# A change to a kernel

A Trainium2 kernel in raw Bass. Each change is traced through the code before it is run; then its result is given, and at the end why.

## The inputs

From the reference program:

~~~python
kernel_name = 'mk_gnn_preln_d2_gnn_r8_0fe3b5'
~~~

The reference program's inputs, by name, type and shape:

~~~text
x: float32 [6250, 64]
src: int32 [200000]
dst: int32 [200000]
edge_attr_64: float32 [200000, 64]
edge_weight: float32 [200000]
L0_gnn_W: float32 [64, 64]
L0_gnn_b: float32 [64]
L1_gnn_W_msg: float32 [128, 64]
L1_gnn_b_msg: float32 [64]
L1_gnn_W_upd: float32 [64, 64]
L1_gnn_b_upd: float32 [64]
L1_gnn_eps: float32 [1]
~~~

## The kernel

This version passes the check below. Parts that the changes do not touch are left out, as marked.

~~~python
import concourse.bass as bass
from concourse import mybir
from contextlib import ExitStack
def two_layer_gnn(
    nc: bass.Bass,
    x: bass.AP,
    src: bass.AP,
    dst: bass.AP,
    edge_attr: bass.AP,
    edge_weight: bass.AP,
    W0: bass.AP,
    b0: bass.AP,
    W_msg: bass.AP,
    b_msg: bass.AP,
    W_upd: bass.AP,
    b_upd: bass.AP,
    eps: bass.AP,
    out: bass.AP,
):
    fp32 = mybir.dt.float32
    i32 = mybir.dt.int32
    u16 = mybir.dt.uint16
# ... lines 23 to 25 left out
    ALU = mybir.AluOpType
    ACT = mybir.ActivationFunctionType
    AX = mybir.AxisListType
    N, D = x.shape
    E = src.shape[0]
    P = 128
    NB = -(-N // P)
    FULL = N // P
    TAIL = N - FULL * P
    KB = 7
    UNITS = NB // KB
    assert UNITS * KB == NB and FULL == NB - 1 and TAIL > 0
    KD = KB * D
    FIRST = UNITS // 2 + 1
    J = 8
    G = P * J
    SLOTS = 4
    NG = -(-E // G)
    NG = -(-NG // SLOTS) * SLOTS
    BODIES = NG // SLOTS
    LAST = NG - 1
    assert (NG - 1) * G < E <= NG * G
    TWICE = NG * G - E
    assert TWICE % J == 0
    WIN = 72
    MAXW = -(-N // WIN)
    DA = D + 1
    HALF = (P, NG - P)
    ROWS2 = (HALF[1] - 1) // 16 * 16
    LN_EPS = 1e-5
    DEG_EPS = 1e-6
    JG = J - 1
    EXTRA = ((1, 1), (1, 1))
    YS = 2
    TWOS = BODIES // 2
    assert BODIES % 2 == 1 and not EXTRA[0][YS // 2] == 0
    JP = [[JG - (s % 2 == 1 and EXTRA[layer][s // 2]) for s in range(SLOTS)] for layer in range(2)]
    JPY = [JP[0], [JP[0][s] - (s == YS) for s in range(SLOTS)]]
    GATHERED = [TWOS * (JPY[0][s] + JPY[1][s]) + JPY[0][s] for s in range(SLOTS)]
    SPLIT = 3
    PAIRS = NG // 2
    PE2 = 2 * P
    PE3 = 3 * P
    h0_table = nc.dram_tensor("h0_table", (N, D), fp32, kind="Internal").ap()
    p1_table = nc.dram_tensor("p1_table", (N, D), fp32, kind="Internal").ap()
    last_src = nc.dram_tensor("last_src", (2, KB, NG, P), i16, kind="Internal").ap()
    QB = (KB + 1) // 2
    BANK = 512
    assert QB * P == BANK and KB * DA <= BANK
    CONSTS = 7
    ctx = ExitStack()
    with ctx:
        def sb(name, shape, dt=fp32):
            return ctx.enter_context(nc.sbuf_tensor(name, shape, dt))
        def sem(name):
            return ctx.enter_context(nc.semaphore(name))
# ... lines 82 to 90 left out
        eps_sb = sb("eps_sb", [P, 1])
        scale1 = sb("scale1", [P, 1])
        node_f = sb("node_f", [P, UNITS])
        parts = sb("parts", [P, NB, SPLIT * D], bf16)
# ... lines 95 to 100 left out
        def prep(flat, n):
            return flat[:, n * 2 * G:(n + 1) * 2 * G].rearrange("p (h e) -> p h e", h=2)
# ... lines 103 to 129 left out
        room = sb("room", [P, 4 * J * D])
        pre = room[:, 0:2 * J * D].rearrange("p (i e) -> p i e", i=2)
        msg = room[:, 2 * J * D:].rearrange("p (i e) -> p i e", i=2)
        hT = room[:, 0:2 * BANK].rearrange("p (i q e) -> p i q e", i=2, q=QB)
        dw = sb("dw", [P, SLOTS, 2, J])
        onehot = sb("onehot", [P, 2, J, WIN])
# ... lines 136 to 147 left out
        ps = ctx.enter_context(nc.psum_tensor("ps", [P, 8, 512], fp32))
# ... lines 149 to 153 left out
        psN = [ps[:, 1 + i, 0:KD] for i in range(2)]
        psH = [ps[:, 5 + i, :].rearrange("p (q e) -> p q e", q=QB) for i in range(2)]
        psP = [ps[:, 7 * i, 0:KD] for i in range(2)]
        psS = ps[:, 7, :]
# ... lines 158 to 188 left out
        s_x1 = sem("x1_ready")
        s_ht = sem("h1_transposed")
        s_htc = sem("h1_T_copied")
        s_seed = sem("sums_seeded")
        s_scale = sem("scale_ready")
        s_cleared = sem("weight_sums_cleared")
        s_last = sem("last_sources_ready")
        s_lastw = sem("last_sources_written")
        s_bc = [[sem(f"src_broadcast{n}_{i}") for i in range(2)] for n in range(2)]
        s_pick = [sem("pick0_ready"), sem("pick1_ready")]
        s_picked = [sem("picked0"), sem("picked1")]
        s_prow = [sem("picked_rows0_ready"), sem("picked_rows1_ready")]
        s_xpicked = [sem("extra0_picked"), sem("extra1_picked")]
        s_xrow = [sem("extra0_rows_ready"), sem("extra1_rows_ready")]
        s_bcy = sem("src_y_broadcast")
        s_ypick = sem("pick_y_ready")
        s_ypicked = sem("y_picked")
        s_yrow = sem("y_rows_ready")
        s_hi = [sem("high_part0"), sem("high_part1")]
        s_rest = [sem("rest_part0"), sem("rest_part1")]
        s_mid = [sem("middle_part0"), sem("middle_part1")]
        s_parts = [sem("parts0_ready"), sem("parts1_ready")]
        s_tab = sem("table1_multiplied")
        s_tabc = sem("table1_copied")
        s_idx = [sem(f"idx_ready{s}") for s in range(SLOTS)]
        s_gat = [sem(f"gathered{s}") for s in range(SLOTS)]
# ... lines 215 to 237 left out
        def width(layer, i):
            return PE3 if EXTRA[layer][i] else PE2
        def extras(layer, b, i):
            return b * sum(EXTRA[layer]) + sum(EXTRA[layer][0:i + 1])
        def unit(t, u):
            return t[:, u * KB:(u + 1) * KB, :]
        def nodes(u):
            return sums_sb[0:D, u * KB * P:(u + 1) * KB * P].rearrange("f (n p) -> f n p", p=P)
        def block_nodes(n):
            return sums_sb[:, n * P:(n + 1) * P]
        @block.sync
        def _(sp):
            for one in (*s_used, *s_prow, s_yrow):
                sp.sem_inc(one, 1)
            for one in (s_msg, *s_acc):
                sp.sem_inc(one, 2)
            sp.sem_inc(s_done, SLOTS)
            def blocks(table, lo, hi):
                return table[lo * P:hi * P, :].rearrange("(n p) d -> p n d", p=P)
            def load_edges(to, a, loaded):
                sp.dma_start(to[:, 0, :], a[0:P * G].rearrange("(r e) -> r e", e=G)).then_inc(loaded, 16)
                sp.dma_start(to[0:ROWS2, 1, :],
                             a[P * G:(P + ROWS2) * G].rearrange("(r e) -> r e", e=G)).then_inc(loaded, 16)
                sp.dma_start(to[ROWS2:HALF[1] - 1, 1, :],
                             a[(P + ROWS2) * G:LAST * G].rearrange("(r e) -> r e", e=G)).then_inc(loaded, 16)
                sp.dma_start(to[HALF[1] - 1:HALF[1], 1, :],
                             a[E - G:E].rearrange("(r e) -> r e", e=G)).then_inc(loaded, 16)
            def load_x(u):
                if u < UNITS - 1:
                    sp.dma_start(unit(x_sb, u), blocks(x, u * KB, (u + 1) * KB)).then_inc(s_x[u], 16)
                else:
                    sp.dma_start(x_sb[:, u * KB:FULL, :], blocks(x, u * KB, FULL)).then_inc(s_x[u], 16)
                    sp.dma_start(x_sb[0:TAIL, FULL, :], x[FULL * P:N, :]).then_inc(s_x[u], 16)
            for u in range(UNITS - 1):
                load_x(u)
            sp.wait_ge(s_pad, 1)
            load_x(UNITS - 1)
            load_edges(src_raw, src, s_src)
            load_edges(dst_raw, dst, s_dst)
            load_edges(w_raw, edge_weight, s_wt)
            def store(table, u, done):
                if u < UNITS - 1:
                    sp.dma_start(blocks(table, u * KB, (u + 1) * KB), unit(h_sb, u)).then_inc(done, 16)
                else:
                    sp.dma_start(blocks(table, u * KB, FULL), h_sb[:, u * KB:FULL, :]).then_inc(done, 16)
                    sp.dma_start(table[FULL * P:N, :], h_sb[0:TAIL, FULL, :]).then_inc(done, 16)
            def load_bc(layer, q, i):
                v = last_src[1].rearrange("k g e -> k (g e)")[:, bass.ds(q * PE2, PE2)].rearrange(
                    "(a k) n -> a k n", a=1)
                sp.dma_start(src_bc[:, i, :, 0:PE2], v.to_broadcast([P, KB, PE2])).then_inc(s_bc[layer][i], 16)
                if EXTRA[layer][i]:
                    v = last_src[0].rearrange("k g e -> k (g e)")[:, bass.ds(q * PE2 + P, P)].rearrange(
                        "(a k) n -> a k n", a=1)
                    sp.dma_start(src_bc[:, i, :, PE2:PE3], v.to_broadcast([P, KB, P])).then_inc(s_bc[layer][i], 16)
# ... lines 292 to 314 left out
            def load_ea(g, s):
                at = E - G if isinstance(g, int) and g == LAST else g * G
                v = edge_attr[bass.ds(at, G), :].rearrange("(p j) d -> p (j d)", j=J)
                sp.dma_start(ea[:, s, :], v).then_inc(s_ea[s], 16)
            for s in range(SLOTS):
                load_ea(s, s)
            def next_bc(layer, b, s):
                sp.wait_ge(s_pick[layer], 2 * b + (s // 2 + 2))
                load_bc(layer, 2 * b + (s // 2 + 3), (s // 2 + 1) % 2)
            def load_y(c):
                v = last_src[0].rearrange("k g e -> k (g e)")[:, bass.ds((c * (2 * SLOTS) + (SLOTS + YS)) * P, P)]
                sp.dma_start(src_y[:, :, 0:P], v.rearrange("(a k) n -> a k n", a=1).to_broadcast([P, KB, P])
                             ).then_inc(s_bcy, 16)
            sp.wait_ge(s_pick[0], 1)
            load_bc(0, 2, 0)
            sp.wait_ge(s_tabw[0], (UNITS + 1) * 16)
            sp.wait_ge(s_parts[0], UNITS)
            load_y(0)
            with sp.Fori(0, TWOS - 1) as c:
                for s in (0, 2):
                    next_bc(0, c * 2, s)
                next_bc(0, c * 2 + 1, 0)
                sp.wait_ge(s_ypick, c + 1)
                load_y(c + 1)
                next_bc(0, c * 2 + 1, 2)
            for s in (0, 2):
                next_bc(0, BODIES - 3, s)
            next_bc(0, BODIES - 2, 0)
            sp.wait_ge(s_pick[0], PAIRS)
            for i in range(2):
                load_bc(1, i, i)
            sp.wait_ge(s_pad, 2)
            for u in range(UNITS):
                load_x(u)
            sp.wait_ge(s_pick[1], 1)
            load_bc(1, 2, 0)
            for u in range(UNITS):
                sp.wait_ge(s_tabc, u + 1)
                store(p1_table, u, s_tabw[1])
            with sp.Fori(0, BODIES - 2) as b:
                for s in range(SLOTS):
                    sp.wait_ge(s_et, b * SLOTS + (s + 1))
                    load_ea((b + 1) * SLOTS + s, s)
                    if s % 2 == 0:
                        next_bc(1, b, s)
            for s in range(SLOTS):
                sp.wait_ge(s_et, (BODIES - 2) * SLOTS + s + 1)
                load_ea((BODIES - 1) * SLOTS + s, s)
                if s == 0:
                    next_bc(1, BODIES - 2, 0)
            for u in range(UNITS):
                sp.wait_ge(s_fin, u + 1)
                store(out, u, s_out)
            sp.wait_ge(s_out, (UNITS + 1) * 16)
        @block.gpsimd
        def _(pool):
            nc.gpsimd.memset(ident[:, :], 0.0).then_inc(s_identf, 1)
            pool.wait_ge(s_identf, 1)
            nc.gpsimd.affine_select(out=ident[:, :], in_=ident[:, :], compare_op=ALU.not_equal, fill=1.0,
                                    base=0, pattern=[[-1, P]], channel_multiplier=1).then_inc(s_const, 1)
# ... lines 375 to 385 left out
            for layer, table in ((0, h0_table), (1, p1_table)):
                if layer == 1:
                    pool.wait_ge(s_agg, UNITS)
                    nc.gpsimd.memset(sums_sb[D:DA, :], 0.0).then_inc(s_cleared, 1)
                pool.wait_ge(s_tabw[layer], (UNITS + 1) * 16)
                def gathers(turn, tiles):
                    for s in range(SLOTS):
                        pool.wait_ge(s_const, CONSTS)
                        pool.wait_ge(s_idx[s], turn)
                        pool.wait_ge(s_used[s], turn)
                        if s == 0:
                            pool.sem_inc(s_passed, 1)
                        for j in range(tiles[s]):
                            nc.gpsimd.indirect_dma_start(
                                out=rows[:, s, j, 0:D], out_offset=None, in_=table[:, :],
                                in_offset=bass.IndirectOffsetOnAxis(ap=idx[:, s, j:j + 1].bitcast(u32), axis=0),
                            ).then_inc(s_gat[s], 16)
                if layer == 0:
                    with pool.Fori(0, TWOS) as c:
                        for odd in range(2):
                            gathers(pool.snap(c * 2 + (odd + 1)), JPY[odd])
# ... lines 407 to 412 left out
        def _(act):
            def copy_dw(layer, g, slot):
                if layer == 0:
                    nc.scalar.copy(dw[:, slot, 1, :].unsqueeze(2), w_tab[:, :, bass.ds(g, 1)])
                nc.scalar.copy(dw[:, slot, 0, :].unsqueeze(2), dst_tab[:, :, bass.ds(g, 1)]).then_inc(s_dw[layer], 1)
            def copy_idx(g, s):
                nc.scalar.copy(idx[:, s, :].unsqueeze(2), src_tab[:, :, bass.ds(g, 1)]).then_inc(s_idx[s], 1)
            def square(layer, u):
                act.wait_ge(s_sub[layer], u + 1)
                if u >= 2:
                    act.wait_ge(s_var[layer], u - 1)
                nc.scalar.activation(sq[:, u % 2, :, :], unit(h_sb, u), ACT.Square).then_inc(s_sq[layer], 1)
            def root(layer, u):
                at = slice(u * KB, (u + 1) * KB)
                act.wait_ge(s_var[layer], u + 1)
                nc.scalar.activation(ln_m[:, 2, at], ln_m[:, 1, at], ACT.Sqrt, bias=ln_eps[:, 0:1],
                                     scale=1.0 / D).then_inc(s_std[layer], 1)
            def high(layer, u):
                nc.scalar.copy(unit(parts, u)[:, :, 0:D], unit(h_sb, u)).then_inc(s_hi[layer], 1)
            def middle(layer, u):
                act.wait_ge(s_rest[layer], u + 1)
                nc.scalar.copy(unit(parts, u)[:, :, D:2 * D], sq[:, u % 2, :, :]).then_inc(s_mid[layer], 1)
            def take(first, to, done):
                for half in range(2):
                    r = HALF[half]
                    act.wait_ge(s_tr, first + half + 1)
                    for m in range(2):
                        last = nc.scalar.copy(
                            to[:, 4 * m:4 * m + 4, half * P:half * P + r],
                            psR[half][:, m, :].rearrange("p (j g) -> p j g", g=P)[:, :, 0:r])
                    last.then_inc(done, 1)
            for u in range(UNITS + 1):
                if u < UNITS:
                    square(0, u)
                if u:
                    root(0, u - 1)
            take(0, src_tab, s_srct)
            act.wait_ge(s_srct, 2)
            for s in range(SLOTS):
                copy_idx(s, s)
            for half in range(2):
                r = HALF[half]
                v = src_f[0:r, half, :].rearrange("r (p j) -> r j p", j=J)[:, JG - 1:J, :]
                for k in range(KB):
                    last = nc.scalar.activation(src_last[0:r, half, :, k, :], v, ACT.Copy, bias=-float(k * P))
            last.then_inc(s_last, 1)
            act.wait_ge(s_h[0], UNITS)
            for u in range(UNITS):
                high(0, u)
            take(2, dst_tab, s_dwt)
            for u in range(UNITS):
                middle(0, u)
            take(4, w_tab, s_dwt)
            act.wait_ge(s_tables, 1)
# ... lines 467 to 469 left out
            def hot(layer, b, s):
                act.wait_ge(s_dw[layer], b * SLOTS + (s + 1))
                act.wait_ge(s_done, b * SLOTS + (layer * NG + s + 1))
                for j in range(J):
                    last = nc.scalar.activation(hots[s][:, j, :], iota[:, :], ACT.Abs, scale=-1.0,
                                                bias=dw[:, s, 0, j:j + 1])
                last.then_inc(s_dist[layer], 1)
                act.wait_ge(s_dist[layer], b * SLOTS + (s + 1))
                nc.scalar.activation(hots[s], hots[s], ACT.Relu, scale=-1.0,
                                     bias=1.0).then_inc(s_oh[layer], 1)
            act.wait_ge(s_zero, 1)
            act.wait_ge(s_tabw[0], (UNITS + 1) * 16)
            act.wait_ge(s_parts[0], UNITS)
            def first(c, odd, last_body):
                b = c * 2 + odd
                for s in range(SLOTS):
                    g = b * SLOTS + s
                    hot(0, b, s)
                    act.wait_ge(s_gat[s], c * (16 * (JPY[0][s] + JPY[1][s])) + 16 * (JPY[0][s] + odd * JPY[1][s]))
                    if last_body:
                        copy_idx(s, s)
                    else:
                        copy_idx((b + 1) * SLOTS + s, s)
                    act.wait_ge(s_dw[0], g + 1)
                    act.wait_ge(s_prow[0], g + 2)
                    if s % 2 and EXTRA[0][s // 2]:
                        act.wait_ge(s_xrow[0], extras(0, b, s // 2))
                    if odd and s == YS:
                        act.wait_ge(s_yrow, c + 2)
                    for j in range(J):
                        last = nc.scalar.activation(wrows[s][:, j, :], rows[:, s, j, :], ACT.Copy,
                                                    scale=dw[:, s, 1, j:j + 1])
                    last.then_inc(s_used[s], 1)
                    act.wait_ge(s_done, g + 3)
                    if last_body and s >= 2:
                        copy_dw(1, s - 2, s - 2)
                    else:
                        copy_dw(0, g + 2, (s + 2) % SLOTS)
            with act.Fori(0, TWOS) as c:
                for odd in range(2):
                    first(c, odd, False)
            first(TWOS, 0, True)
            act.wait_ge(s_scale, 1)
            for u in range(UNITS + 3):
                if u >= 3:
                    v = u - 3
                    act.wait_ge(s_ht, v + 1)
                    if v >= 2:
                        act.wait_ge(s_tab, v - 1)
                    nc.scalar.copy(hT[:, v % 2, 0:QB - 1, :], psH[v % 2][:, 0:QB - 1, :])
                    nc.scalar.copy(hT[0:D, v % 2, QB - 1, :], psH[v % 2][0:D, QB - 1, :]).then_inc(s_htc, 1)
                if u < UNITS:
                    square(1, u)
                if 1 <= u <= UNITS:
                    root(1, u - 1)
                if u >= 3:
                    act.wait_ge(s_htc, v + 1)
                    nc.scalar.activation(nodes(v)[:, 0:KB:2, :], hT[0:D, v % 2, :, :], ACT.Copy,
                                         scale=scale1[0:D, 0:1])
                    nc.scalar.activation(nodes(v)[:, 1:KB:2, :], hT[D:P, v % 2, 0:QB - 1, :], ACT.Copy,
                                         scale=scale1[D:P, 0:1]).then_inc(s_seed, 1)
            act.wait_ge(s_picked[0], NG)
            for u in range(UNITS):
                act.wait_ge(s_tabc, u + 1)
                high(1, u)
                if u:
                    middle(1, u - 1)
            middle(1, UNITS - 1)
            def message(b, s):
                act.wait_ge(s_et, b * SLOTS + (s + 1))
                nc.scalar.copy(eT[:, :], psT[:, :]).then_inc(s_etc, 1)
                hot(1, b, s)
                act.wait_ge(s_used[s], b + (1 + BODIES + 1))
                nc.scalar.activation(msgs[s], pre[:, s % 2, :], ACT.Gelu_apprx_tanh).then_inc(s_msg, 1)
            act.wait_ge(s_tabw[1], (UNITS + 1) * 16)
            act.wait_ge(s_parts[1], UNITS)
            with act.Fori(0, BODIES - 1) as b:
                for s in range(SLOTS):
                    message(b, s)
                    act.wait_ge(s_done, b * SLOTS + (NG + s + 3))
                    copy_dw(1, b * SLOTS + (s + 2), (s + 2) % SLOTS)
                    copy_idx((b + 1) * SLOTS + s, s)
            for s in range(SLOTS):
                message(BODIES - 1, s)
                if s < 2:
                    act.wait_ge(s_done, 2 * NG - SLOTS + s + 3)
                    copy_dw(1, NG - SLOTS + s + 2, s + 2)
            for u in range(UNITS):
                act.wait_ge(s_fin_b, u + 1)
                nc.scalar.activation(unit(h_sb, u), unit(h_sb, u), ACT.Gelu_apprx_tanh).then_inc(s_fin_g, 1)
        @block.tensor
        def _(pe):
            pe.wait_ge(s_const, CONSTS)
            def turn(a, half, to):
                r = HALF[half]
                v = a[0:r, half, :].rearrange("r (p j) -> r j p", j=J)
                for j in range(J):
                    last = nc.tensor.transpose(to[:, j // 4, (j % 4) * P:(j % 4) * P + r],
                                               v[:, j, :], ident[0:r, 0:r])
                last.then_inc(s_tr, 1)
# ... lines 570 to 573 left out
            for half in range(2):
                r = HALF[half]
                for q in range(2):
                    last = nc.tensor.transpose(psS[0:1, q * 256 + half * P:q * 256 + half * P + r],
                                               stat[0:r, half, q * 3:q * 3 + 1], ident[0:r, 0:r])
            last.then_inc(s_stat_t, 1)
            pe.wait_ge(s_dstf, 1)
            pe.wait_ge(s_srct, 1)
            turn(dst_f, 0, psR[0])
            pe.wait_ge(s_srct, 2)
            turn(dst_f, 1, psR[1])
            pe.wait_ge(s_rowf, 1)
            nc.tensor.matmul(psS[:, 0:NG], ones_row[:, :], row_f[:, 0, :],
                             start=True, stop=True).then_inc(s_base_ps, 1)
            pe.wait_ge(s_wt, 64)
            for half in range(2):
                pe.wait_ge(s_dwt, half + 1)
                turn(w_raw, half, psR[half])
            def gather(layer, b, s, shift):
                g = b * SLOTS + (s + shift)
                pair = 2 * b + (s + shift) // 2
                at = (s + shift) % 2 * P
                pe.wait_ge(s_pick[layer], pair + 1)
                if shift:
                    pe.wait_ge(s_prow[layer], g)
                for n in range(NB):
                    last = nc.tensor.matmul(psG[(s + shift) % 2], pick[layer][(s + shift) // 2 % 2][:, n, at:at + P],
                                            parts[:, n, :], start=(n == 0), stop=(n == NB - 1))
                last.then_inc(s_picked[layer], 1)
            def extra(layer, i, half):
                for n in range(half * NB // 2, (half + 1) * NB // 2):
                    last = nc.tensor.matmul(psX, pick[layer][i][:, n, PE2:PE3], parts[:, n, :],
                                            start=(n == 0), stop=(n == NB - 1))
                return last
            def next_gathers(layer, b, s):
                i = (s + 1) // 2 % 2
                if s % 2:
                    gather(layer, b, s, 1)
                    if EXTRA[layer][i]:
                        pe.wait_ge(s_xrow[layer], extras(layer, b + (s + 1) // SLOTS, i) - 1)
                        extra(layer, i, 0)
                else:
                    if EXTRA[layer][i]:
                        extra(layer, i, 1).then_inc(s_xpicked[layer], 1)
                    gather(layer, b, s, 1)
            def gather_y(c):
                pe.wait_ge(s_ypick, c + 1)
                pe.wait_ge(s_yrow, c + 1)
                for n in range(NB):
                    last = nc.tensor.matmul(psY, pick_y[:, n, :], parts[:, n, :], start=(n == 0), stop=(n == NB - 1))
                last.then_inc(s_ypicked, 1)
            def product(layer, s, lhs, width, sets, done):
                for j in range(J):
                    at = j % sets * width
                    last = nc.tensor.matmul(psW[s % 2][at:at + width, :], lhs(j), hots[s][:, j, :],
                                            start=(j < sets), stop=(j >= J - sets))
                last.then_inc(done[layer], 1)
            def window(layer, b, s, lhs, width, sets):
                pe.wait_ge(s_oh[layer], b * SLOTS + (s + 1))
                pe.wait_ge(s_acc[layer], b * SLOTS + (s + 1))
                product(layer, s, lhs, width, sets, s_win)
            def more_flags(b):
                return pe.value_load(row_i[0:1, bass.ds(b * SLOTS, 1), 3], min_val=0, max_val=2 ** SLOTS - 1)
            def more_windows(layer, b, s, lhs, width, sets, more):
                g = b * SLOTS + s
                with pe.If((more & (1 << s)) > 0):
                    count = pe.value_load(row_i[0:1, bass.ds(g, 1), 1], min_val=1, max_val=MAXW)
                    before = pe.value_load(row_i[0:1, bass.ds(g, 1), 2], min_val=0, max_val=MAXW * NG)
                    with pe.Fori(0, count - 1) as i:
                        pe.wait_ge(s_more_oh[layer], before + i + 1)
                        product(layer, s, lhs, width, sets, s_more_win)
            idle = ident[:, :].bitcast(bf16)
            def busy(n):
                for _ in range(n):
                    nc.tensor.matmul(psG[0], idle[:, 0:P], idle[:, 0:SPLIT * D], start=True, stop=True)
            pe.wait_ge(s_parts[0], UNITS)
            pe.wait_ge(s_dwt, 4)
            gather(0, 0, 0, 0)
            if EXTRA[0][0]:
                extra(0, 0, 0)
            pe.wait_ge(s_tables, 1)
            def first(c, odd, last_body):
                b = c * 2 + odd
                for s in range(SLOTS):
                    if not (last_body and s == SLOTS - 1):
                        next_gathers(0, b, s)
                    if odd and s == YS - 2:
                        gather_y(c)
                    if s == 0:
                        more = more_flags(b)
                    if last_body and s == SLOTS - 1:
                        pe.wait_ge(s_prow[0], NG)
                        busy(28)
                    if s % 2:
                        for r in (s - 1, s):
                            pe.wait_ge(s_used[r], b + 2)
                            window(0, b, r, lambda j, r=r: wrows[r][:, j, :], DA, 1)
                        for r in (s - 1, s):
                            more_windows(0, b, r, lambda j, r=r: wrows[r][:, j, :], DA, 1, more)
            with nc.Fori(0, TWOS, engines=(mybir.EngineType.PE,), hint_back_edge=True) as c:
                for odd in range(2):
                    first(c, odd, False)
            first(TWOS, 0, True)
            pe.wait_ge(s_done, NG + SLOTS)
            pe.wait_ge(s_acc[0], NG + 2)
            pe.wait_ge(s_w, 16 * 11)
            def sums_product(u, rows_of, W, width, to):
                for k in range(KB):
                    last = nc.tensor.matmul(to[:, k * width:(k + 1) * width], block_nodes(u * KB + k)[0:rows_of, :], W,
                                            start=True, stop=True)
                return last
            for u in range(UNITS + 4):
                if u < UNITS:
                    if u >= 2:
                        pe.wait_ge(s_x1, u - 1)
                    sums_product(u, DA, W0_sb[:, :], DA, psU[u % 2]).then_inc(s_agg, 1)
                busy(16)
                if 3 <= u < UNITS + 3:
                    v = u - 3
                    pe.wait_ge(s_h[1], v + 1)
                    if v >= 2:
                        pe.wait_ge(s_htc, v - 1)
                    for q in range(QB):
                        w = min(2, KB - 2 * q) * D
                        last = nc.tensor.transpose(psH[v % 2][0:w, q, :],
                                                   unit(h_sb, v)[:, 2 * q:min(2 * q + 2, KB), :].rearrange(
                                                       "p n d -> p (n d)"), ident[:, :])
                    last.then_inc(s_ht, 1)
                if u >= 4:
                    v = u - 4
                    pe.wait_ge(s_htc, v + 1)
                    if v >= 2:
                        pe.wait_ge(s_tabc, v - 1)
                    for q in range(QB):
                        w = min(2, KB - 2 * q) * D
                        last = nc.tensor.matmul(psP[v % 2][:, q * P:q * P + w], hT[0:w, v % 2, q, :],
                                                W1a_sb[0:w, 0:w], start=True, stop=True)
                    last.then_inc(s_tab, 1)
            def edge_transpose(b, s, shift):
                slot = (s + shift) % SLOTS
                g = b * SLOTS + (s + shift)
                pe.wait_ge(s_ea[slot], (b + (s + shift) // SLOTS + 1) * 16)
                if shift:
                    pe.wait_ge(s_etc, g)
                for q in range(J // 2):
                    last = nc.tensor.transpose(psT[:, q * P:(q + 1) * P], ea[:, slot, q * P:(q + 1) * P],
                                               ident[:, :])
                last.then_inc(s_et, 1)
            def edge_product(b, s, shift):
                g = b * SLOTS + (s + shift)
                pe.wait_ge(s_etc, g + 1)
                if shift:
                    pe.wait_ge(s_used[s], b + (1 + BODIES + 1))
                for q in range(J // 2):
                    last = nc.tensor.matmul(psM[:, q * P:(q + 1) * P], eT[:, q * P:(q + 1) * P],
                                            W1b_sb[:, :], start=True, stop=True)
                last.then_inc(s_em, 1)
            pe.wait_ge(s_tabc, UNITS)
            edge_transpose(0, 0, 0)
            pe.wait_ge(s_parts[1], UNITS)
            gather(1, 0, 0, 0)
            if EXTRA[1][0]:
                extra(1, 0, 0)
            edge_product(0, 0, 0)
            def second(b, last_body):
                for s in range(SLOTS):
                    if not (last_body and s == SLOTS - 1):
                        edge_transpose(b, s, 1)
                        if last_body and s == 1:
                            gather(1, b, s, 1)
                        elif not (last_body and s == 2):
                            next_gathers(1, b, s)
                    last_group = last_body and s == SLOTS - 1
                    if last_group:
                        pe.wait_ge(s_prow[1], NG)
                        busy(28)
                    if s % 2:
                        pe.wait_ge(s_msg, b * SLOTS + (s + 1 + 2))
                        for r in (s - 1, s):
                            window(1, b, r, lambda j, r=r: msgs[r][:, j * D:(j + 1) * D], D, 2)
                    if not last_group:
                        edge_product(b, s, 1)
                    if s == 0:
                        more = more_flags(b)
                    if s % 2:
                        for r in (s - 1, s):
# ... lines 760 to 765 left out
            for u in range(UNITS):
                if u >= 2:
                    pe.wait_ge(s_fin_b, u - 1)
                sums_product(u, P, Wu_sb[:, :], D, psN[u % 2]).then_inc(s_fin_mm, 1)
                busy(5)
        @block.vector
        def _(dve):
            at = [0, 0]
            def meta(ins):
                at[0] += 1
                ins.then_inc(s_dvm, 1)
                dve.wait_ge(s_dvm, at[0])
            def step(ins):
                at[1] += 1
                ins.then_inc(s_ln, 1)
                dve.wait_ge(s_ln, at[1])
# ... lines 782 to 788 left out
            def m(q, u):
                return ln_m[:, q, u * KB:(u + 1) * KB]
            def mb(q, u):
                return m(q, u).unsqueeze(2).to_broadcast([P, KB, D])
            def centre(layer, u):
                step(nc.vector.tensor_reduce(m(0, u), unit(x_sb, u), AX.X, ALU.add))
                nc.vector.scalar_tensor_tensor(out=unit(h_sb, u), in0=mb(0, u), scalar=-1.0 / D,
                                               in1=unit(x_sb, u), op0=ALU.mult,
                                               op1=ALU.add).then_inc(s_sub[layer], 1)
            def variance(layer, u):
                dve.wait_ge(s_sq[layer], u + 1)
                nc.vector.tensor_reduce(m(1, u), sq[:, u % 2, :, :], AX.X, ALU.add).then_inc(s_var[layer], 1)
            def normed(layer, u):
                dve.wait_ge(s_std[layer], u + 1)
                step(nc.vector.reciprocal(m(3, u), m(2, u)))
                nc.vector.scalar_tensor_tensor(out=unit(h_sb, u), in0=unit(h_sb, u), scalar=0.0,
                                               in1=mb(3, u), op0=ALU.max, op1=ALU.mult).then_inc(s_h[layer], 1)
            def rest(layer, u):
                dve.wait_ge(s_hi[layer], u + 1)
                if u >= 2:
                    dve.wait_ge(s_parts[layer], u - 1)
                nc.vector.tensor_tensor(sq[:, u % 2, :, :], unit(h_sb, u), unit(parts, u)[:, :, 0:D],
                                        ALU.subtract).then_inc(s_rest[layer], 1)
            def low(layer, u):
                dve.wait_ge(s_mid[layer], u + 1)
                nc.vector.tensor_tensor(unit(parts, u)[:, :, 2 * D:3 * D], sq[:, u % 2, :, :],
                                        unit(parts, u)[:, :, D:2 * D], ALU.subtract).then_inc(s_parts[layer], 1)
            for u in range(UNITS + 2):
                if u < UNITS:
# ... lines 818 to 856 left out
            meta(nc.vector.tensor_copy(row_i[:, :, 3], row_f[:, 2, :]))
            rest(0, 0)
            rest(0, 1)
            dve.wait_ge(s_base_ps, 1)
            meta(nc.vector.tensor_copy(base_bc[:, :], psS[:, 0:NG]))
# ... lines 862 to 865 left out
            def onehots(layer, slot, done):
                nc.vector.tensor_tensor(hots[slot], iota[:, :].unsqueeze(1).to_broadcast([P, J, WIN]),
                                        dw[:, slot, 0, :].unsqueeze(2).to_broadcast([P, J, WIN]),
                                        ALU.is_equal).then_inc(done, 1)
            def sources(layer, i, turn):
                dve.wait_ge(s_bc[layer][i], turn * (32 if width(layer, i) == PE3 else 16))
            def pick_half(layer, i, half):
                w = width(layer, i)
                for c in range(0, FIRST) if half == 0 else range(FIRST, UNITS):
                    last = nc.vector.tensor_scalar(pick[layer][i][:, c * KB:(c + 1) * KB, :], src_bc[:, i, :, 0:w],
                                                   node_f[:, c:c + 1], None, ALU.is_equal)
                if half == 1:
                    last.then_inc(s_pick[layer], 1)
                return last
            def next_pick(layer, b, s):
                if s % 2:
                    dve.wait_ge(s_picked[layer], b * SLOTS + (s + 1))
                    dve.wait_ge(s_pick[layer], 2 * b + (s + 3) // 2)
                    sources(layer, (s + 3) // 2 % 2, b + ((s + 3) // 4 + 1))
                    pick_half(layer, (s + 3) // 2 % 2, 0)
                else:
                    pick_half(layer, (s // 2 + 1) % 2, 1)
            def second_pick(layer):
                dve.wait_ge(s_pick[layer], 1)
                sources(layer, 1, 1)
                pick_half(layer, 1, 0)
            def picked_rows(layer, b, s, shift):
                slot = (s + shift) % SLOTS
                dve.wait_ge(s_picked[layer], b * SLOTS + (s + shift + 1))
                nc.vector.tensor_reduce(rows[:, slot, JG, 0:D], psG[slot % 2].rearrange("p (q d) -> p d q", q=SPLIT),
                                        AX.X, ALU.add).then_inc(s_prow[layer], 1)
            def extra_rows(layer, b, s):
                dve.wait_ge(s_xpicked[layer], extras(layer, b, s // 2))
                nc.vector.tensor_reduce(rows[:, s + 1, JG - 1, 0:D], psX.rearrange("p (q d) -> p d q", q=SPLIT),
                                        AX.X, ALU.add).then_inc(s_xrow[layer], 1)
            def pick_y_part(c, lo, hi):
                if lo == 0:
                    dve.wait_ge(s_bcy, c * 16 + 16)
                for k in range(lo, hi):
                    last = nc.vector.tensor_scalar(pick_y[:, k * KB:(k + 1) * KB, :], src_y[:, :, 0:P],
                                                   node_f[:, k:k + 1], None, ALU.is_equal)
                if hi == UNITS:
                    last.then_inc(s_ypick, 1)
            def y_rows(c):
                dve.wait_ge(s_ypicked, c + 1)
                nc.vector.tensor_reduce(rows[:, YS, JG - 1, 0:D], psY.rearrange("p (q d) -> p d q", q=SPLIT),
                                        AX.X, ALU.add).then_inc(s_yrow, 1)
            def more_flags(b):
                return dve.value_load(row_i[0:1, bass.ds(b * SLOTS, 1), 3], min_val=0, max_val=2 ** SLOTS - 1)
            def base_of(b, s):
                return dve.value_load(row_i[0:1, bass.ds(b * SLOTS + s, 1), 0], min_val=0, max_val=N - 1)
# ... lines 917 to 941 left out
            for u in range(UNITS):
                low(0, u)
                if u + 2 < UNITS:
                    rest(0, u + 2)
            dve.wait_ge(s_tr, 6)
            sources(0, 0, 1)
# ... lines 948 to 951 left out
            picked_rows(0, 0, 0, 0)
            def first(c, odd, last_body):
                b = c * 2 + odd
                for s in range(SLOTS):
                    if not last_body or s == 0:
                        next_pick(0, b, s)
                    if s == 0:
                        more = more_flags(b)
                    if last_body and s == 0:
                        nc.vector.memset(x_sb[:, FULL, :], 0.0).then_inc(s_pad, 1)
                    if s % 2 == 0:
                        base0 = base_of(b, s)
                    else:
                        base1 = base_of(b, s)
                    if last_body and s == 2:
                        pick_half(1, 0, 1)
                    if not (last_body and s == SLOTS - 1):
                        if s % 2 == 0 and EXTRA[0][s // 2]:
                            extra_rows(0, b, s)
                        picked_rows(0, b, s, 1)
                    if odd and s == YS - 1:
                        y_rows(c)
                    if not odd and not last_body and s % 2:
                        pick_y_part(c, s // 2 * (UNITS // 2), UNITS // 2 if s == 1 else UNITS)
                    if last_body and s == 1:
                        dve.wait_ge(s_picked[0], NG - 2)
                        dve.wait_ge(s_pick[0], PAIRS)
                        sources(1, 0, 1)
                        pick_half(1, 0, 0)
                    if s % 2:
                        sums(0, b, s - 1, DA, base0, more)
                        sums(0, b, s, DA, base1, more)
            with dve.Fori(0, TWOS) as c:
                for odd in range(2):
                    first(c, odd, False)
            first(TWOS, 0, True)
            def residual(u):
                dve.wait_ge(s_agg, u + 1)
                dve.wait_ge(s_x[u], 64 if u == UNITS - 1 else 32)
                agg = psU[u % 2].rearrange("p (n f) -> p n f", f=DA)
                step(nc.vector.tensor_scalar_add(deg[:, 0, :], agg[:, :, D], DEG_EPS))
                step(nc.vector.reciprocal(deg[:, 1, :], deg[:, 0, :]))
                step(nc.vector.tensor_tensor(unit(h_sb, u), agg[:, :, 0:D],
                                             deg[:, 1, :].unsqueeze(2).to_broadcast([P, KB, D]), ALU.mult))
                nc.vector.scalar_tensor_tensor(out=unit(x_sb, u), in0=unit(h_sb, u), scalar=0.0, in1=unit(x_sb, u),
                                               op0=ALU.max, op1=ALU.add).then_inc(s_x1, 1)
                dve.wait_ge(s_x1, u + 1)
            def table_rows(u):
                dve.wait_ge(s_tab, u + 1)
                nc.vector.tensor_tensor(unit(h_sb, u), psP[u % 2].rearrange("p (n d) -> p n d", d=D),
                                        bm_bc[:, :].unsqueeze(1).to_broadcast([P, KB, D]), ALU.add).then_inc(s_tabc, 1)
            dve.wait_ge(s_w, 16 * 11)
            nc.vector.tensor_scalar_add(scale1[:, :], eps_sb[:, :], 1.0).then_inc(s_scale, 1)
            dve.wait_ge(s_scale, 1)
            for u in range(UNITS + 4):
                if u < UNITS:
                    residual(u)
                    centre(1, u)
                if 2 <= u < UNITS + 2:
                    normed(1, u - 2)
                if 1 <= u <= UNITS:
                    variance(1, u - 1)
                if u >= 4:
                    table_rows(u - 4)
            dve.wait_ge(s_seed, UNITS)
            dve.wait_ge(s_cleared, 1)
            rest(1, 0)
            for u in range(UNITS):
                if u + 1 < UNITS:
                    rest(1, u + 1)
                low(1, u)
            dve.wait_ge(s_picked[0], NG)
            second_pick(1)
            def message_sum(b, s, shift, whole=False):
                slot = (s + shift) % SLOTS
                g = b * SLOTS + (s + shift)
                dve.wait_ge(s_em, g + 1)
                dve.wait_ge(s_gat[slot], 16 * GATHERED[slot]
                            + (b + (s + shift) // SLOTS + 1) * (16 * JP[1][slot]) + whole * 16 * (J - JP[1][slot]))
                if not whole:
                    dve.wait_ge(s_prow[1], g + 2)
                    if slot % 2 and EXTRA[1][slot // 2]:
                        dve.wait_ge(s_xrow[1], extras(1, b, slot // 2))
                dve.wait_ge(s_msg, g + 1)
                nc.vector.tensor_tensor(pre[:, slot % 2, :].rearrange("p (j d) -> p j d", d=D),
                                        psM.rearrange("p (j d) -> p j d", d=D), rows[:, slot, :, 0:D],
                                        ALU.add).then_inc(s_used[slot], 1)
            picked_rows(1, 0, 0, 0)
            message_sum(0, 0, 0)
            def second(b, last_body):
                for s in range(SLOTS):
                    if not last_body or s == 0:
                        next_pick(1, b, s)
                    if s == 0:
                        more = more_flags(b)
                    if s % 2 == 0:
                        even = base_of(b, s)
                    else:
                        odd = base_of(b, s)
                    if not (last_body and s == SLOTS - 1):
                        whole = last_body and s == 2
                        if s % 2 == 0 and EXTRA[1][s // 2] and not whole:
                            extra_rows(1, b, s)
                        if not whole:
                            picked_rows(1, b, s, 1)
                        message_sum(b, s, 1, whole)
# ... lines 1058 to 1073 left out
_INS = ["x", "src", "dst", "edge_attr_64", "edge_weight", "L0_gnn_W", "L0_gnn_b", "L1_gnn_W_msg",
        "L1_gnn_b_msg", "L1_gnn_W_upd", "L1_gnn_b_upd", "L1_gnn_eps"]
_OUTS = [((6250, 64), "float32")]
def kernel(**inputs):
# ... lines 1078 to 1083 left out
    for name in _INS:
        a = _np.ascontiguousarray(inputs[name])
        arrays[f"in_{name}_dram"] = a
        args.append(nc.dram_tensor(f"in_{name}_dram", a.shape, _mybir.dt.from_np(a.dtype), kind="ExternalInput").ap())
    for i, (shape, dtype) in enumerate(_OUTS):
        dt = _mybir.dt.from_np(_np.dtype(dtype))
        args.append(nc.dram_tensor(f"out_{i}_dram", shape, dt, kind="ExternalOutput").ap())
# ... lines 1091 to 1095 left out
~~~

## The check

Each version is built for the chip and then run in the instruction-level simulator with its race detector on. The run must end, and the outputs must be finite and agree with the reference within bounds. A version can fail by a data race, a semaphore race, a deadlock, NaN or inf, wrong values, a read of memory that it has not written, or a refusal by the build. The simulator fills memory that was never written with NaN and refuses most reads of bytes that still belong to an earlier tile. The race detector takes semaphore waits and drains, with what follows from them, as order. Queue order serves between TensorE's matmuls and transposes, except in the row-tile case below; on another engine it does not order a compute instruction's write after an earlier compute instruction's read, whatever the distance. It also counts as data races, when nothing orders them, two engines on one PSUM bank and 32-partition quadrant, reads included; two matmuls from different row tiles of one tiling mode into one bank and quadrant; and two Pool instructions in which different Q7 cores both read or both write the same 16 partitions, the cores being counted from each operand's start partition. A wait on an engine's compute instruction covers its earlier compute instructions. Most reads of SBUF or PSUM bytes last written under another tensor's name are refused, padding included.

## Change 1, to the kernel above

~~~diff
--- before.py
+++ after.py
@@ -340,12 +340,14 @@
             for s in (0, 2):
                 next_bc(0, BODIES - 3, s)
             next_bc(0, BODIES - 2, 0)
+            sp.wait_ge(s_ypicked, TWOS)
+            for u in range(UNITS - 1):
+                load_x(u)
             sp.wait_ge(s_pick[0], PAIRS)
             for i in range(2):
                 load_bc(1, i, i)
             sp.wait_ge(s_pad, 2)
-            for u in range(UNITS):
-                load_x(u)
+            load_x(UNITS - 1)
             sp.wait_ge(s_pick[1], 1)
             load_bc(1, 2, 0)
             for u in range(UNITS):
@@ -510,31 +512,48 @@
                     first(c, odd, False)
             first(TWOS, 0, True)
             act.wait_ge(s_scale, 1)
-            for u in range(UNITS + 3):
+            def copy_hT(v):
+                act.wait_ge(s_ht, v + 1)
+                if v >= 2:
+                    act.wait_ge(s_tab, v - 1)
+                    act.wait_ge(s_seed, v - 1)
+                nc.scalar.copy(hT[:, v % 2, 0:QB - 1, :], psH[v % 2][:, 0:QB - 1, :])
+                nc.scalar.copy(hT[0:D, v % 2, QB - 1, :], psH[v % 2][0:D, QB - 1, :]).then_inc(s_htc, 1)
+            def seed(v):
+                act.wait_ge(s_htc, v + 1)
+                nc.scalar.activation(nodes(v)[:, 0:KB:2, :], hT[0:D, v % 2, :, :], ACT.Copy,
+                                     scale=scale1[0:D, 0:1])
+                nc.scalar.activation(nodes(v)[:, 1:KB:2, :], hT[D:P, v % 2, 0:QB - 1, :], ACT.Copy,
+                                     scale=scale1[D:P, 0:1]).then_inc(s_seed, 1)
+            def high_of(u):
+                act.wait_ge(s_tabc, u + 1)
+                high(1, u)
+            act.wait_ge(s_picked[0], NG)
+            for u in range(UNITS):
                 if u >= 3:
-                    v = u - 3
-                    act.wait_ge(s_ht, v + 1)
-                    if v >= 2:
-                        act.wait_ge(s_tab, v - 1)
-                    nc.scalar.copy(hT[:, v % 2, 0:QB - 1, :], psH[v % 2][:, 0:QB - 1, :])
-                    nc.scalar.copy(hT[0:D, v % 2, QB - 1, :], psH[v % 2][0:D, QB - 1, :]).then_inc(s_htc, 1)
-                if u < UNITS:
-                    square(1, u)
-                if 1 <= u <= UNITS:
+                    copy_hT(u - 3)
+                if u >= UNITS - 2:
+                    high_of(u - (UNITS - 2))
+                square(1, u)
+                if u:
                     root(1, u - 1)
                 if u >= 3:
-                    act.wait_ge(s_htc, v + 1)
-                    nc.scalar.activation(nodes(v)[:, 0:KB:2, :], hT[0:D, v % 2, :, :], ACT.Copy,
-                                         scale=scale1[0:D, 0:1])
-                    nc.scalar.activation(nodes(v)[:, 1:KB:2, :], hT[D:P, v % 2, 0:QB - 1, :], ACT.Copy,
-                                         scale=scale1[D:P, 0:1]).then_inc(s_seed, 1)
-            act.wait_ge(s_picked[0], NG)
-            for u in range(UNITS):
-                act.wait_ge(s_tabc, u + 1)
-                high(1, u)
-                if u:
-                    middle(1, u - 1)
-            middle(1, UNITS - 1)
+                    seed(u - 3)
+            copy_hT(UNITS - 3)
+            root(1, UNITS - 1)
+            copy_hT(UNITS - 2)
+            seed(UNITS - 3)
+            copy_hT(UNITS - 1)
+            middle(1, 0)
+            middle(1, 1)
+            high_of(2)
+            high_of(3)
+            seed(UNITS - 2)
+            for u in range(2, UNITS):
+                middle(1, u)
+                if u + 2 < UNITS:
+                    high_of(u + 2)
+            seed(UNITS - 1)
             def message(b, s):
                 act.wait_ge(s_et, b * SLOTS + (s + 1))
                 nc.scalar.copy(eT[:, :], psT[:, :]).then_inc(s_etc, 1)
@@ -597,6 +616,8 @@
                 if shift:
                     pe.wait_ge(s_prow[layer], g)
                 for n in range(NB):
+                    if not shift and n % KB == 0:
+                        pe.wait_ge(s_parts[layer], n // KB + 1)
                     last = nc.tensor.matmul(psG[(s + shift) % 2], pick[layer][(s + shift) // 2 % 2][:, n, at:at + P],
                                             parts[:, n, :], start=(n == 0), stop=(n == NB - 1))
                 last.then_inc(s_picked[layer], 1)
@@ -646,7 +667,6 @@
             def busy(n):
                 for _ in range(n):
                     nc.tensor.matmul(psG[0], idle[:, 0:P], idle[:, 0:SPLIT * D], start=True, stop=True)
-            pe.wait_ge(s_parts[0], UNITS)
             pe.wait_ge(s_dwt, 4)
             gather(0, 0, 0, 0)
             if EXTRA[0][0]:
@@ -661,11 +681,11 @@
                         gather_y(c)
                     if s == 0:
                         more = more_flags(b)
-                    if last_body and s == SLOTS - 1:
-                        pe.wait_ge(s_prow[0], NG)
-                        busy(28)
                     if s % 2:
                         for r in (s - 1, s):
+                            if last_body and r == SLOTS - 1:
+                                pe.wait_ge(s_prow[0], NG)
+                                busy(28)
                             pe.wait_ge(s_used[r], b + 2)
                             window(0, b, r, lambda j, r=r: wrows[r][:, j, :], DA, 1)
                         for r in (s - 1, s):
@@ -687,7 +707,7 @@
                     if u >= 2:
                         pe.wait_ge(s_x1, u - 1)
                     sums_product(u, DA, W0_sb[:, :], DA, psU[u % 2]).then_inc(s_agg, 1)
-                busy(16)
+                    busy(16)
                 if 3 <= u < UNITS + 3:
                     v = u - 3
                     pe.wait_ge(s_h[1], v + 1)
@@ -730,7 +750,6 @@
                 last.then_inc(s_em, 1)
             pe.wait_ge(s_tabc, UNITS)
             edge_transpose(0, 0, 0)
-            pe.wait_ge(s_parts[1], UNITS)
             gather(1, 0, 0, 0)
             if EXTRA[1][0]:
                 extra(1, 0, 0)
@@ -1013,13 +1032,19 @@
                     variance(1, u - 1)
                 if u >= 4:
                     table_rows(u - 4)
-            dve.wait_ge(s_seed, UNITS)
-            dve.wait_ge(s_cleared, 1)
-            rest(1, 0)
-            for u in range(UNITS):
+                if u == UNITS + 1:
+                    rest(1, 0)
+                    rest(1, 1)
+                if u == UNITS + 2:
+                    low(1, 0)
+            low(1, 1)
+            rest(1, 2)
+            for u in range(2, UNITS):
                 if u + 1 < UNITS:
                     rest(1, u + 1)
                 low(1, u)
+            dve.wait_ge(s_seed, UNITS)
+            dve.wait_ge(s_cleared, 1)
             dve.wait_ge(s_picked[0], NG)
             second_pick(1)
             def message_sum(b, s, shift, whole=False):
~~~

### Trace

1. Inventory.
- SP: `load_x(0..5)` moves ahead of `s_pick[0] >= PAIRS`, behind `sp.wait_ge(s_ypicked, TWOS)`; only `load_x(UNITS - 1)` stays behind `s_pad`. Touches x_sb and s_x.
- ACT: the layer boundary is rewritten as `copy_hT`, `seed`, `high_of`. Touches hT, psH (banks 5, 6), sums_sb, parts, sq, s_htc, s_seed, s_hi, s_mid.
- PE `gather`: waits per unit on s_parts when `shift` is 0. Two full s_parts waits go.
- PE: `busy(28)` with its s_prow wait moves between windows 2 and 3 of the last body; `busy(16)` runs only for u < 7.
- DVE: `rest(1,0)`, `rest(1,1)`, `low(1,0)` move into the u loop; the s_seed and s_cleared waits move after the last `low`.

2. Numbers. N = 6250 and D = 64 give NB = 49, UNITS = 7, FULL = 48, QB = 4. BODIES is odd, and TWOS = (BODIES-1)/2.

3. Early x loads: who still uses those bytes? The allocations of x_sb and pick_y are left out. Sizes suggest why s_ypicked was chosen: 49·64·4 = 12544 bytes for x_sb, and 49·128·2 = 12544 for a two-byte pick_y. If they overlap, pick_y's last reader is `gather_y(TWOS-1)`, whose last matmul makes s_ypicked equal TWOS. Its writers are covered because `gather_y` waits `s_ypick >= c + 1`; `pick_y_part` has then read src_y as well. The pad memset touches only block 48, in unit 6, which still loads after `s_pad >= 2`. Units 0 to 5 cover blocks 0 to 41. The residual needs `s_x[u]` at 32, or 64 for the last unit: 16+16 and 32+32. The counts agree.

4. Could SP block a producer there? Before the new wait it has issued `next_bc(0, BODIES-2, 0)`, that is pair 2(BODIES-2)+3 = PAIRS-1, the last broadcast of layer 0. The last `load_y` was issued inside the loop at c = TWOS-2. `gather_y(TWOS-1)` runs in body BODIES-2 at s = 0 and needs nothing further from SP. No cycle.

5. ACT order written out: u=0..2 squares and roots; u=3 copy0, sq3, root2, seed0; u=4 copy1, sq4, root3, seed1; u=5 copy2, high0, sq5, root4, seed2; u=6 copy3, high1, sq6, root5, seed3. Then copy4, root6, copy5, seed4, copy6, mid0, mid1, high2, high3, seed5, mid2, high4, mid3, high5, mid4, high6, mid5, mid6, seed6. Each of copy, seed, high and middle occurs seven times, in ascending order, so the counts line up.

6. hT reuse: does copy(v) overwrite a buffer still being read? It waits `s_tab >= v-1` for PE's product of v-2 and `s_seed >= v-1` for ACT's own read. For copy5 this is s_seed 4, and seed3 was issued before it. For copy6 it is 5, and seed4 was issued just before. For copy4 it is 3, and seed2 was issued at u=5. Both readers are finished, and no wait names a later seed. psH is protected by PE's `s_htc >= v-1`.

7. Deadlock across the three engines, middle trip. DVE u=5 `normed(1,3)` needs root3, from ACT u=4, which needs s_var 4; variance(3) ran at DVE u=4. DVE u=6 `normed(1,4)` needs root4, behind high0 on ACT; high0 needs s_tabc 1, given at DVE u=4. DVE u=7 needs root5, behind high1, needing s_tabc 2 from DVE u=5, and behind copy3, needing s_ht 4 from PE u=6, whose s_h 4 came at DVE u=5. Each precedes its consumer.

8. Deadlock, last trips. DVE u=8: `normed(1,6)` needs root6, behind copy4; copy4 needs s_ht 5 (PE u=7, s_h 5 from DVE u=6), s_tab 3 and s_seed 3. Variance(6) ran at DVE u=7. Then table_rows(4) needs PE's product 4, which needs s_htc 5 from copy4 and s_tabc 3. rest0 and rest1 need s_hi 1 and 2, both issued already. copy6 needs s_ht 7; PE u=9 needs s_h 7, given before the two rests. DVE u=9: table_rows(5) needs product 5 after copy5; low0 needs mid0, which needs rest0. DVE u=10: table_rows(6) needs copy6. Then low1 needs mid1, rest2 needs high2 (s_tabc 3), rest3 needs high3, low2 needs mid2, rest4 needs high4, and so on to low6. Nothing waits backwards.

9. sq slots: may rest0 overwrite sq[0] while variance(6) reads it on the same DVE? Queue order does not count as order for that write. But `normed(1,6)` earlier in u=8 waits `s_std >= 7`, produced by root6, which waited `s_var >= 7`. That closes both slots, variance(5) included. rest2 onward waits `s_parts >= u-1`, hence low(u-2), which itself waited for middle(u-2). Square6 is ACT's last write of sq, and variance(6) had waited for it.

10. parts: do the early high writes meet layer-0 readers? `act.wait_ge(s_picked[0], NG)` now stands before the ACT loop. The last gather is issued at s = 2 of the last body, after the extra halves and every gather_y on the in-order PE. The Trainium skill's TensorE page has matmuls complete in program order, so the count covers them all. high_of reads h_sb after `s_tabc >= u+1`, as required.

11. Per-unit gather: n = 0, 7, …, 42 wait for s_parts 1 to 7 and read only blocks below that count. extra follows the seventh wait. In layer 0, psR is protected by s_dwt 4, and psS by s_pick[0], which comes after base_bc on DVE. In layer 1, `s_tabc` UNITS precedes the gather, so psU, psP and psH reads are over whichever bank psG occupies.

12. Moved DVE waits: who relied on s_seed and s_cleared? `pre` shares room bytes with hT, and message_sum follows `dve.wait_ge(s_seed, UNITS)`. ACT's msg half begins at element 1024, beyond hT's 1024 elements. sums_sb accumulation in layer 1 follows both waits. Seeds write partitions 0 to 63 and Pool's memset writes partition 64. The seed's write of unit v follows s_ht v+1, later on PE than sums_product(v).

13. busy: `busy(28)` keeps `s_prow[0] >= NG` directly before it, so psG[0] has been read. window(2) ahead of it has its own s_oh, s_acc and s_used waits. Dropping `busy(16)` for u >= 7 removes only idle matmuls, whose results nobody consumes.

14. Weighing. No fault was found. The riskiest new access is rest(1,0)'s write to sq[0] inside the loop, closed by `dve.wait_ge(s_std[layer], u + 1)` in normed(1,6). Residual doubt is confined to left-out allocations: what else shares x_sb, or aliases near hT. The forecast is that the version passes.

Verdict before the run: it passes the check (chance of passing: 87 in 100).

### Result

The version passed the check. It also gave the right result on a Trainium2 chip.

## Why change 1 passed

A near version failed with a data race:

~~~text
RaceCondition: Single-core race (core 0)
WRITE(room) without proper synchronization with prior op READ(room) which is Activation instruction #4010, but this WRITE is only synchronized with Activation instructions through #4009.
Prior Instruction I-1549 : ACT Activation wait:S[h1_T_copied]>=4 out=[dt.float32@sums_sb_set+2688:[[6322, 64], [256, 4], [1, 128]]] in=[dt.float32@room_set+512:[[2048, 64], [1, 512]], 0, dt.float32@scale1_set:[[1, 64], [1, 1]], 0] func=ActivationFunctionType.Copy 
Current Instruction I-1559 : ACT TensorCopy wait:S[table1_multiplied]>=4 out=[dt.float32@room_set+512:[[2048, 128], [1, 384]]] in=[dt.float32@ps_set+3072:[[4096, 128], [1, 384]]] 
~~~

From that version to this one:

~~~diff
--- before.py
+++ after.py
@@ -517,4 +517,5 @@
                 if v >= 2:
                     act.wait_ge(s_tab, v - 1)
+                    act.wait_ge(s_seed, v - 1)
                 nc.scalar.copy(hT[:, v % 2, 0:QB - 1, :], psH[v % 2][:, 0:QB - 1, :])
                 nc.scalar.copy(hT[0:D, v % 2, QB - 1, :], psH[v % 2][0:D, QB - 1, :]).then_inc(s_htc, 1)
~~~

The place most easily broken is the reuse of the two-slot `hT`, a view of `room`. The new tail issues `copy_hT(UNITS - 2)`, that is copy 5, before seed 4. Copy 5 overwrites slot 1, which seed 3 reads.

The near version's message names that pair. The earlier ACT read waits `h1_T_copied` >= 4 and reads `room_set+512`, so it is seed 3. The later write waits `table1_multiplied` >= 4 and starts at the same offset, so it is copy 5. Its `s_tab` wait covers PE's read of product 3, not ACT's own read. Its `s_ht` wait reaches back through normed 5 to root 5, issued just before seed 3; this is likely #4009, one short of #4010.

`act.wait_ge(s_seed, v - 1)` requires 4 there, and seed 3 raises that count to 4. Copy 6 needs 5, given by seed 4, issued immediately before it. Both producers come earlier on ACT, so the wait adds no cycle.

In the kernel before the change, seed 4 stood between copy 4 and copy 5. Its `act.wait_ge(s_htc, v + 1)` waited for copy 4, and a wait on an engine's compute instruction covers its earlier compute instructions, seed 3 included. The deciding rule comes from the check's statement and the message: queue order on ACT does not order a write after an earlier read.

The trace in hindsight. The forecast was right. Step 6 decided it: it asked whether copy(v) overwrites a buffer still being read, and closed that with `s_seed >= v-1`, at 4 for copy 5 and 5 for copy 6.

Step 14 ranked the write to sq[0] as riskiest; the near run shows the `hT` reuse failing without its wait. Step 3's overlap of `x_sb` with `pick_y` was a guess from sizes, and step 11's PSUM banks and its psS protection rested partly on left-out lines. The pass settles those doubts for the simulator check; the right result on the chip was a separate run.

To carry over. When ACT copies into a double buffer are moved ahead of other ACT work, check that a semaphore wait still covers ACT's own earlier read of the reused slot, since a wait on another engine's read may stop short of it.
